# A change to a kernel

A Trainium2 kernel in Tile. Each change is traced through the code before it is run; then its result is given, and at the end why.

## The inputs

From the reference program:

~~~python
kernel_name = 'mk_recurrent_d1_jaxref_r4_6749d9'
~~~

The reference program's inputs, by name, type and shape:

~~~text
L0_attn_x: float32 [8, 512, 512]
L0_attn_Wq: float32 [512, 512]
L0_attn_bq: float32 [512]
L0_attn_Wk: float32 [512, 512]
L0_attn_bk: float32 [512]
L0_attn_Wv: float32 [512, 512]
L0_attn_bv: float32 [512]
L0_attn_Wo: float32 [512, 512]
L0_attn_bo: float32 [512]
L0_ffn_SU_ug: float32 [512]
L0_ffn_SU_dp: float32 [2048]
L0_ffn_Wscale_ug: float32 [4096]
L0_ffn_Wscale_dp: float32 [512]
L0_ffn_W_up: float32 [2048, 512]
L0_ffn_W_gate: float32 [2048, 512]
L0_ffn_W_down: float32 [512, 2048]
~~~

## The kernel

This version passes the check below.

~~~python
from contextlib import ExitStack
import concourse.bass as bass
import concourse.tile as tile
from concourse import mybir
from concourse.masks import make_identity
from concourse._compat import with_exitstack
F32 = mybir.dt.float32
AF = mybir.ActivationFunctionType
ALU = mybir.AluOpType
PSUM = bass.MemoryType.PSUM
DRAM = bass.MemoryType.DRAM
P1, P2, P7, P3, P4, P5, P6 = range(7)
@with_exitstack
def kernel_body(
    ctx: ExitStack,
    tc: tile.TileContext,
    x: bass.AP,
    wq_t: bass.AP,
    wk_t: bass.AP,
    wv_t: bass.AP,
    wo_t: bass.AP,
    wup_t: bass.AP,
    wgate_t: bass.AP,
    wdown_t: bass.AP,
    cols: bass.AP,
    bo: bass.AP,
    wscale_dp: bass.AP,
    out: bass.AP,
):
    nc = tc.nc
    P = 128
    B, L, D = x.shape
    FF = wup_t.shape[1]
    KD = D // P
    NT = L // P
    NF = FF // P
    NG = NF // 2
    EPS = 1e-5
    QSCALE = 32 ** -0.5
    const = ctx.enter_context(tc.tile_pool(name="const", bufs=1))
    xop = ctx.enter_context(tc.tile_pool(name="xop", bufs=1))
    hop = ctx.enter_context(tc.tile_pool(name="hop", bufs=4))
    wpool = ctx.enter_context(tc.tile_pool(name="wpool", bufs=4))
    xin = ctx.enter_context(tc.tile_pool(name="xin", bufs=1))
    keep = ctx.enter_context(tc.tile_pool(name="keep", bufs=1))
    t4 = ctx.enter_context(tc.tile_pool(name="t4", bufs=8))
    snap = ctx.enter_context(tc.tile_pool(name="snap", bufs=6))
    small = ctx.enter_context(tc.tile_pool(name="small", bufs=2))
    ps = ctx.enter_context(tc.tile_pool(name="ps", bufs=2, space=PSUM))
    dram = ctx.enter_context(tc.tile_pool(name="dram", bufs=1, space=DRAM))
    cols_sb = const.tile([P, cols.shape[1]], F32, tag="cols", name="cols_sb")
    offs = {}
    at = 0
    for name, n in (
        ("bq", KD), ("bk", KD), ("bv", KD), ("su_ug", KD),
        ("su_dp", NF), ("w_up", NF), ("w_gate", NF),
    ):
        offs[name] = at
        at += n
    def col(name, i, n=1):
        return cols_sb[:, offs[name] + i : offs[name] + i + n]
    bo_c = const.tile([P, KD], F32, tag="bo_c", name="bo_c")
    wsc_c = const.tile([P, KD], F32, tag="wsc_c", name="wsc_c")
    ident = const.tile([P, P], F32, tag="ident", name="ident")
    had = const.tile([P, P], F32, tag="had", name="had")
    ones = const.tile([P, 1], F32, tag="ones", name="ones")
    su_ug = const.tile([P, KD], F32, tag="su_ug", name="su_ug")
    su_dp = const.tile([P, NF], F32, tag="su_dp", name="su_dp")
    def load_x(b):
        t = xin.tile([P, NT, D], F32, tag="x", name=f"x_{b}")
        nc.sync.dma_start(t, x[b].rearrange("(n p) d -> p n d", p=P))
        return t
    def layernorm(b, xt):
        mv = small.tile([P, NT, 2], F32, tag="mv", name=f"mv_{b}")
        for t in range(NT):
            st = small.tile([P, 6], F32, tag="st", name=f"st_{b}_{t}")
            nc.vector.bn_stats(st, xt[:, t, :])
            nc.vector.bn_aggr(mv[:, t, :], st)
        rstd = small.tile([P, NT], F32, tag="rstd", name=f"rstd_{b}")
        nc.vector.tensor_scalar(rstd, mv[:, :, 1], EPS, None, ALU.add)
        nc.scalar.activation(rstd, rstd, AF.Sqrt)
        nc.vector.reciprocal(rstd, rstd)
        for t in range(NT):
            nc.vector.tensor_scalar(
                xt[:, t, :], xt[:, t, :], mv[:, t, 0:1], rstd[:, t : t + 1],
                ALU.subtract, ALU.mult,
            )
    def transposed(b, xt, xo):
        s = b % 2
        for t in range(NT):
            pt = ps.tile([P, KD, P], F32, tag="t", name=f"pt_{b}_{t}")
            for c in range(KD):
                nc.tensor.transpose(pt[:, c, :], xt[:, t, c * P : (c + 1) * P], ident)
            nc.scalar.copy(
                xo[:, :, 2 * s : 2 * s + 2, t * P : (t + 1) * P].rearrange("p j h t -> p h j t"),
                pt.rearrange("p (h j) t -> p h j t", h=2),
            )
    def encode_tokens(eng, o):
        eng.tensor_tensor(o[..., P5, :], o[..., P7, :], o[..., P1, :], ALU.subtract)
        eng.tensor_tensor(o[..., P6, :], o[..., P3, :], o[..., P5, :], ALU.subtract)
        eng.tensor_tensor(o[..., P4, :], o[..., P2, :], o[..., P6, :], ALU.subtract)
        eng.tensor_tensor(o[..., P7, :], o[..., P3, :], o[..., P7, :], ALU.subtract)
    def encode_weights(eng, w):
        eng.tensor_tensor(w[:, :, P5, :], w[:, :, P7, :], w[:, :, P4, :], ALU.add)
        eng.tensor_tensor(w[:, :, P6, :], w[:, :, P5, :], w[:, :, P1, :], ALU.subtract)
        eng.tensor_tensor(w[:, :, P3, :], w[:, :, P2, :], w[:, :, P6, :], ALU.subtract)
        eng.tensor_tensor(w[:, :, P7, :], w[:, :, P1, :], w[:, :, P7, :], ALU.subtract)
    kept = {}
    def new_w(name):
        return wpool.tile([P, 2, 7, P], F32, tag="w", name=f"w_{name}")
    def keep_w(name, w):
        d = dram.tile([P, 2 * 7 * P], F32, tag=f"d_{name}", name=f"d_{name}")
        nc.sync.dma_start(d, w.rearrange("p j s e -> p (j s e)"))
        kept[name] = d
        return w
    def stream_w(name):
        w = new_w(name)
        nc.sync.dma_start(w.rearrange("p j s e -> p (j s e)"), kept[name])
        return w
    def raw_w(name, src, r0, dr, c0, dc, eng):
        w = new_w(name)
        for a in range(2):
            for b in range(2):
                place = (P1, P2, P7, P4)[2 * a + b]
                nc.sync.dma_start(
                    w[:, :, place, :],
                    src[r0 + b * dr : r0 + b * dr + 2 * P, c0 + a * dc : c0 + a * dc + P].rearrange(
                        "(j p) e -> p j e", p=P
                    ),
                )
        encode_weights(eng, w)
        return keep_w(name, w)
    tail = []
    def step():
        if tail:
            tail.pop(0)()
    def flush():
        while tail:
            step()
    def group(name, ws, os, dst, then, bias=(None, None), late=False):
        n = len(ws)
        def product(p, i, first, ks=None):
            for k in ks or range(n):
                nc.tensor.matmul(
                    p, ws[k][:, i, :], os[k][:, i, :],
                    start=(first and k == 0), stop=(k == n - 1), skip_group_check=True,
                )
        def snapshot(p, what, b):
            s = snap.tile([P, L], F32, tag="s", name=f"{what}_{name}")
            if b is None:
                nc.scalar.copy(s, p)
            else:
                nc.scalar.activation(s, p, AF.Identity, bias=b)
            return s
        px = ps.tile([P, L], F32, tag="px", name=f"px_{name}")
        py = ps.tile([P, L], F32, tag="py", name=f"py_{name}")
        pz = ps.tile([P, L], F32, tag="pz", name=f"pz_{name}")
        if late:
            product(px, P1, True, range(n - 1))
            step()
            product(py, P2, True, range(n - 1))
            flush()
            product(px, P1, True, range(n - 1, n))
            product(py, P2, True, range(n - 1, n))
        else:
            product(px, P1, True)
            product(py, P2, True)
            step()
        sa = snapshot(px, "sa", bias[0])
        nc.vector.tensor_tensor(dst[0], sa, py, ALU.add)
        product(px, P6, False)
        flush()
        sb = snapshot(px, "sb", bias[1])
        product(pz, P7, True)
        product(px, P5, False)
        sc = snapshot(px, "sc", bias[1])
        nc.vector.tensor_tensor(dst[2], sc, pz, ALU.add)
        def last_x():
            product(px, P3, False)
        def last_z():
            product(pz, P4, False)
            nc.vector.tensor_tensor(dst[1], sb, pz, ALU.add)
            then(px)
        tail.extend((last_x, last_z))
    def attention(p, xo, get_w):
        xs = [xo[:, 0], xo[:, 1]]
        cos = []
        def project(m, g, then):
            w = get_w(m, g)
            lo = t4.tile([P, 2, L], F32, tag="t", name=f"{m}lo_{p}_{g}")
            hi = t4.tile([P, 2, L], F32, tag="t", name=f"{m}hi_{p}_{g}")
            b = (col("b" + m, g), col("b" + m, g + 2))
            def whole(px):
                nc.scalar.activation(lo[:, 1], px, AF.Identity, bias=b[0])
                then((lo, hi))
            group(f"{m}_{p}_{g}", [w[:, 0], w[:, 1]], xs, (lo[:, 0], hi[:, 0], hi[:, 1]), whole, b)
        def elu_plus_one(t, name):
            neg = t4.tile([P, 2, L], F32, tag="t", name=f"neg_{name}")
            nc.vector.tensor_scalar(neg, t, 0.0, None, ALU.min)
            nc.scalar.activation(neg, neg, AF.Exp)
            nc.vector.scalar_tensor_tensor(t, t, 0.0, neg, ALU.max, ALU.add)
        def heads(g):
            co = hop.tile([P, 7, L], F32, tag="h", name=f"co_{p}_{g}")
            cos.append(co)
            phi = {}
            def with_k(ks):
                phi["k"] = ks
                for h in range(2):
                    elu_plus_one(ks[h], f"k_{p}_{g}_{h}")
            def with_v(vs):
                ks = phi["k"]
                for h in range(2):
                    nc.gpsimd.tensor_tensor(vs[h], vs[h], ks[h], ALU.mult)
                    for s in range(2):
                        nc.vector.tensor_tensor_scan(
                            ks[h][:, s], ones.to_broadcast([P, L]), vs[h][:, s], 0.0, ALU.mult, ALU.add
                        )
            def with_q(qs):
                ks = phi["k"]
                for h in range(2):
                    elu_plus_one(qs[h], f"q_{p}_{g}_{h}")
                    nc.vector.scalar_tensor_tensor(
                        co[:, h : h + 3 : 2, :], ks[h], QSCALE, qs[h], ALU.mult, ALU.mult
                    )
                encode_tokens(nc.gpsimd, co)
            project("k", g, with_k)
            project("v", g, with_v)
            project("q", g, with_q)
        for g in range(2):
            heads(g)
        return cos
    def project_out(p, co, get_w, s_sb):
        def out_tiles(g):
            w = get_w("o", g)
            b = (bo_c[:, g : g + 1], bo_c[:, g + 2 : g + 3])
            group(
                f"o_{p}_{g}", [w[:, 0], w[:, 1]], co,
                (s_sb[:, g, 0], s_sb[:, g + 2, 0], s_sb[:, g + 2, 1]),
                lambda px: nc.scalar.activation(s_sb[:, g, 1], px, AF.Identity, bias=b[0]), b,
            )
        for g in range(2):
            out_tiles(g)
    def hidden(p, f, xo, get_w):
        xs = [xo[:, 0], xo[:, 1]]
        w = get_w("gate", f)
        lo = t4.tile([P, 2, L], F32, tag="t", name=f"glo_{p}_{f}")
        hi = t4.tile([P, 2, L], F32, tag="t", name=f"ghi_{p}_{f}")
        def with_gate(px):
            nc.scalar.activation(lo[:, 0], lo[:, 0], AF.Silu, scale=col("w_gate", f))
            nc.scalar.activation(lo[:, 1], px, AF.Silu, scale=col("w_gate", f))
            nc.scalar.activation(hi, hi, AF.Silu, scale=col("w_gate", f + NG))
        group(f"gate_{p}_{f}", [w[:, 0], w[:, 1]], xs, (lo[:, 0], hi[:, 0], hi[:, 1]), with_gate)
        w = get_w("up", f)
        ulo = t4.tile([P, 1, L], F32, tag="u", bufs=2, name=f"ulo_{p}_{f}")
        uhi = t4.tile([P, 2, L], F32, tag="t", name=f"uhi_{p}_{f}")
        ho = hop.tile([P, 7, L], F32, tag="h", name=f"ho_{p}_{f}")
        def with_up(px):
            nc.gpsimd.tensor_tensor(ho[:, P1], lo[:, 0], ulo[:, 0], ALU.mult)
            nc.vector.tensor_tensor(ho[:, P7], lo[:, 1], px, ALU.mult)
            nc.gpsimd.tensor_tensor(ho[:, P2 : P3 + 1 : 2], hi, uhi, ALU.mult)
            encode_tokens(nc.gpsimd, ho)
        group(f"up_{p}_{f}", [w[:, 0], w[:, 1]], xs, (ulo[:, 0], uhi[:, 0], uhi[:, 1]), with_up)
        return ho
    def down(p, half, hos, get_w, d_sb):
        def out_tiles(g):
            ws = [get_w("down", (g, 2 * half + k)) for k in range(2)]
            wl = [ws[k // 2][:, k % 2] for k in range(4)]
            if half == 0:
                dst = (d_sb[:, g, 0], d_sb[:, g + 2, 0], d_sb[:, g + 2, 1])
                def then(px):
                    nc.scalar.copy(d_sb[:, g, 1], px)
            else:
                lo = t4.tile([P, 1, L], F32, tag="u", bufs=2, name=f"dlo_{p}_{g}")
                hi = t4.tile([P, 2, L], F32, tag="t", name=f"dhi_{p}_{g}")
                dst = (lo[:, 0], hi[:, 0], hi[:, 1])
                def then(px):
                    nc.vector.tensor_tensor(d_sb[:, g, 1], d_sb[:, g, 1], px, ALU.add)
                    nc.gpsimd.tensor_tensor(d_sb[:, g, 0], d_sb[:, g, 0], lo[:, 0], ALU.add)
                    nc.gpsimd.tensor_tensor(d_sb[:, g + 2], d_sb[:, g + 2], hi, ALU.add)
            group(f"dn_{p}_{half}_{g}", wl, hos, dst, then, late=(g == 0))
        for g in range(2):
            out_tiles(g)
    def finish(p, s_sb, d_sb):
        for o in (0, 2, 1, 3):
            nc.scalar.activation(d_sb[:, o], d_sb[:, o], AF.Silu, scale=wsc_c[:, o : o + 1])
            nc.gpsimd.tensor_tensor(s_sb[:, o], s_sb[:, o], d_sb[:, o], ALU.mult)
        for s in range(2):
            b = 2 * p + s
            for t in range(NT):
                y = small.tile([P, D], F32, tag="y", name=f"y_{b}_{t}")
                nc.sync.dma_start(y, x[b, t * P : (t + 1) * P, :])
                pt = ps.tile([P, KD, P], F32, tag="t", name=f"po_{b}_{t}")
                for o in range(KD):
                    nc.tensor.transpose(pt[:, o, :], s_sb[:, o, s, t * P : (t + 1) * P], ident)
                nc.vector.tensor_tensor(y, y, pt.rearrange("p o t -> p (o t)"), ALU.add)
                nc.sync.dma_start(out[b, t * P : (t + 1) * P, :], y)
    def butterfly(eng, dst, src, h):
        s = src.rearrange("p (a t h) e -> p a t (h e)", t=2, h=h)
        d = dst.rearrange("p (a t h) e -> p a t (h e)", t=2, h=h)
        eng.tensor_tensor(d[:, :, 0], s[:, :, 0], s[:, :, 1], ALU.add)
        eng.tensor_tensor(d[:, :, 1], s[:, :, 0], s[:, :, 1], ALU.subtract)
    def folded_w(name, src, f):
        r = t4.tile([P, KD, 2 * P], F32, tag="t", name=f"r_{name}_{f}")
        r2 = t4.tile([P, KD, 2 * P], F32, tag="t", name=f"r2_{name}_{f}")
        for a in range(2):
            c0 = (a * NG + f) * P
            nc.sync.dma_start(
                r[:, :, a * P : (a + 1) * P], src[:, c0 : c0 + P].rearrange("(c p) e -> p c e", p=P)
            )
        butterfly(nc.vector, r2, r, 2)
        butterfly(nc.vector, r, r2, 1)
        w = new_w(f"{name}_{f}")
        for b in range(2):
            p = ps.tile([P, 2, 2, P], F32, tag="t", name=f"pw_{name}_{f}_{b}")
            nc.tensor.matmul(
                p.rearrange("p j a e -> p (j a e)"), had,
                r[:, 2 * b : 2 * b + 2].rearrange("p c e -> p (c e)"), start=True, stop=True,
            )
            for j in range(2):
                place = (slice(P1, P7 + 1, 2), slice(P2, P4 + 1, 3))[b]
                nc.scalar.activation(
                    w[:, j, place, :], p[:, j], AF.Copy, scale=su_ug[:, 2 * b + j : 2 * b + j + 1]
                )
        encode_weights(nc.vector, w)
        return keep_w(f"{name}_{f}", w)
    wd_f = dram.tile([FF, D], F32, tag="wd_f", name="wd_f")
    def butterflies_down(o):
        rr = keep.tile([P, 2, NF, P], F32, tag="d", name=f"rd_{o}")
        r, r2 = rr[:, 0], rr[:, 1]
        nc.sync.dma_start(r, wdown_t[:, o * P : (o + 1) * P].rearrange("(c p) e -> p c e", p=P))
        butterfly(nc.gpsimd, r2, r, 8)
        butterfly(nc.gpsimd, r, r2, 4)
        butterfly(nc.gpsimd, r2, r, 2)
        butterfly(nc.gpsimd, r, r2, 1)
        return r
    def fold_down(o, r):
        for a in range(NF // 4):
            p = ps.tile([P, 4, P], F32, tag="t", name=f"pwd_{o}_{a}")
            nc.tensor.matmul(
                p.rearrange("p c e -> p (c e)"), had,
                r[:, 4 * a : 4 * a + 4].rearrange("p c e -> p (c e)"), start=True, stop=True,
            )
            nc.vector.tensor_tensor(
                r[:, 4 * a : 4 * a + 4], p,
                su_dp[:, 4 * a : 4 * a + 4].unsqueeze(2).to_broadcast([P, 4, P]), ALU.mult,
            )
        nc.sync.dma_start(wd_f[:, o * P : (o + 1) * P].rearrange("(c p) e -> p c e", p=P), r)
    sources = {"q": wq_t, "k": wk_t, "v": wv_t, "o": wo_t}
    def first_w(m, g):
        if m == "gate":
            return folded_w(m, wgate_t, g)
        if m == "up":
            return folded_w(m, wup_t, g)
        if m == "down":
            og, jp = g
            return raw_w(f"down_{og}_{jp}", wd_f, jp * 2 * P, FF // 2, og * P, 2 * P, nc.gpsimd)
        return raw_w(f"{m}_{g}", sources[m], 0, 2 * P, g * P, 2 * P, nc.gpsimd)
    def later_w(m, g):
        return stream_w(f"down_{g[0]}_{g[1]}" if m == "down" else f"{m}_{g}")
    order = [(m, g) for g in range(2) for m in ("k", "v", "q")]
    for f in range(NG):
        order += [("gate", f), ("up", f)]
        if f == 0:
            order += [("o", 0), ("o", 1)]
        if f % (NG // 2) == NG // 2 - 1:
            order += [("down", (g, 2 * (2 * f // NG) + k)) for g in range(2) for k in range(2)]
    queue = [(p, *key) for p in range(B // 2) for key in order]
    ahead = []
    def ask(n):
        while queue and len(ahead) < n:
            p, m, g = queue.pop(0)
            ahead.append(((m, g), (first_w if p == 0 else later_w)(m, g)))
    def get_w(m, g):
        ask(1)
        key, w = ahead.pop(0)
        assert key == (m, g), (key, m, g)
        ask(2)
        return w
    xs = [load_x(0), load_x(1)]
    nc.sync.dma_start(cols_sb, cols)
    nc.sync.dma_start(bo_c, bo.rearrange("(c p) -> p c", p=P))
    nc.sync.dma_start(wsc_c, wscale_dp.rearrange("(c p) -> p c", p=P))
    make_identity(nc, ident)
    nc.vector.memset(ones, 1.0)
    had2 = const.tile([P, P], F32, tag="had2", name="had2")
    src = ident
    for i in range(7):
        dst = had if i % 2 == 0 else had2
        s = src.rearrange("p (a t h) -> p a t h", t=2, h=1 << i)
        d = dst.rearrange("p (a t h) -> p a t h", t=2, h=1 << i)
        nc.vector.tensor_tensor(d[:, :, 0, :], s[:, :, 0, :], s[:, :, 1, :], ALU.add)
        nc.vector.tensor_tensor(d[:, :, 1, :], s[:, :, 0, :], s[:, :, 1, :], ALU.subtract)
        src = dst
    nc.vector.tensor_scalar(su_ug, col("su_ug", 0, KD), D ** -0.5, None, ALU.mult)
    nc.vector.tensor_tensor(su_dp, col("su_dp", 0, NF), col("w_up", 0, NF), ALU.mult)
    nc.vector.tensor_scalar(wsc_c, wsc_c, FF ** -0.5, None, ALU.mult)
    xo = xop.tile([P, 2, 7, L], F32, tag="xo", name="xo_0")
    for b in range(2):
        layernorm(b, xs[b])
        transposed(b, xs[b], xo)
    for p in range(B // 2):
        encode_tokens(nc.vector, xo)
        co = attention(p, xo, get_w)
        s_sb = keep.tile([P, KD, 2, L], F32, tag="s", name=f"s_{p}")
        more = p + 1 < B // 2
        for half in range(2):
            hos = []
            for k in range(NG // 2):
                hos.append(hidden(p, half * (NG // 2) + k, xo, get_w))
                if half == 0 and k == 0:
                    project_out(p, co, get_w, s_sb)
                if p == 0 and half == 0 and k < 2:
                    for o in (2 * k, 2 * k + 1):
                        fold_down(o, butterflies_down(o))
                if more and half == 1 and k == 0:
                    xs = [load_x(2 * p + 2), load_x(2 * p + 3)]
                if more and half == 1 and k == 1:
                    for s in range(2):
                        layernorm(2 * p + 2 + s, xs[s])
            if more and half == 1:
                xo = xop.tile([P, 2, 7, L], F32, tag="xo", name=f"xo_{p + 1}")
                for s in range(2):
                    transposed(2 * p + 2 + s, xs[s], xo)
            if half == 0:
                d_sb = keep.tile([P, KD, 2, L], F32, tag="d", name=f"d_{p}")
            down(p, half, hos, get_w, d_sb)
        flush()
        finish(p, s_sb, d_sb)
_OUT = (8, 512, 512)
def kernel(**inputs):
    import numpy as np
    import concourse.bacc as bacc
    from concourse.bass_utils import run_bass_kernel_spmd
    a = {k[3:]: np.asarray(v) for k, v in inputs.items()}
    def columns(v):
        return v.reshape(-1, 128).T
    laid = {
        "x": a["attn_x"],
        "wq_t": a["attn_Wq"].T,
        "wk_t": a["attn_Wk"].T,
        "wv_t": a["attn_Wv"].T,
        "wo_t": a["attn_Wo"].T,
        "wup_t": a["ffn_W_up"].T,
        "wgate_t": a["ffn_W_gate"].T,
        "wdown_t": a["ffn_W_down"].T,
        "cols": np.concatenate(
            [
                columns(a[n])
                for n in (
                    "attn_bq", "attn_bk", "attn_bv", "ffn_SU_ug", "ffn_SU_dp", "ffn_Wscale_ug",
                )
            ],
            axis=1,
        ),
        "bo": a["attn_bo"],
        "wscale_dp": a["ffn_Wscale_dp"],
    }
    nc = bacc.Bacc("TRN2", target_bir_lowering=False, num_devices=1)
    arrays, args = {}, []
    for name, v in laid.items():
        v = np.ascontiguousarray(v)
        arrays[f"in_{name}_dram"] = v
        args.append(
            nc.dram_tensor(f"in_{name}_dram", v.shape, mybir.dt.from_np(v.dtype), kind="ExternalInput").ap()
        )
    args.append(nc.dram_tensor("out_0_dram", _OUT, F32, kind="ExternalOutput").ap())
    with tile.TileContext(nc) as tc:
        kernel_body(tc, *args)
    r = run_bass_kernel_spmd(nc, [arrays], core_ids=[0])
    return r.results[0]["out_0_dram"]
~~~

## The check

Each version is built for the chip and then run in the instruction-level simulator with its race detector on. The run must end, and the outputs must be finite and agree with the reference within bounds. A version can fail by a data race, a semaphore race, a deadlock, NaN or inf, wrong values, a read of memory that it has not written, or a refusal by the build. The simulator fills memory that was never written with NaN and refuses most reads of bytes that still belong to an earlier tile. Tile gives a tile its slot at its first write; tiles of one tag take their slots in the order in which the code first writes them, while other ready work may be reordered; a deadlock over slots is found when the kernel is built. The race detector takes semaphore waits and drains, with what follows from them, as order. Queue order serves between TensorE's matmuls and transposes, except in the row-tile case below; on another engine it does not order a compute instruction's write after an earlier compute instruction's read, whatever the distance. It also counts as data races, when nothing orders them, two engines on one PSUM bank and 32-partition quadrant, reads included; two matmuls from different row tiles of one tiling mode into one bank and quadrant; and two Pool instructions in which different Q7 cores both read or both write the same 16 partitions, the cores being counted from each operand's start partition. A wait on an engine's compute instruction covers its earlier compute instructions. Most reads of SBUF or PSUM bytes last written under another tensor's name are refused, padding included.

## Change 1, to the kernel above

~~~diff
--- before.py
+++ after.py
@@ -66,8 +66,9 @@
     ones = const.tile([P, 1], F32, tag="ones", name="ones")
     su_ug = const.tile([P, KD], F32, tag="su_ug", name="su_ug")
     su_dp = const.tile([P, NF], F32, tag="su_dp", name="su_dp")
-    def load_x(b):
-        t = xin.tile([P, NT, D], F32, tag="x", name=f"x_{b}")
+    def load_x(b, t=None):
+        if t is None:
+            t = xin.tile([P, NT, D], F32, tag="x", name=f"x_{b}")
         nc.sync.dma_start(t, x[b].rearrange("(n p) d -> p n d", p=P))
         return t
     def layernorm(b, xt):
@@ -91,10 +92,20 @@
             pt = ps.tile([P, KD, P], F32, tag="t", name=f"pt_{b}_{t}")
             for c in range(KD):
                 nc.tensor.transpose(pt[:, c, :], xt[:, t, c * P : (c + 1) * P], ident)
-            nc.scalar.copy(
-                xo[:, :, 2 * s : 2 * s + 2, t * P : (t + 1) * P].rearrange("p j h t -> p h j t"),
-                pt.rearrange("p (h j) t -> p h j t", h=2),
-            )
+            o = xo[:, :, :, t * P : (t + 1) * P]
+            if s == 0:
+                nc.scalar.copy(
+                    o[:, :, P1 : P2 + 1].rearrange("p j h t -> p h j t"),
+                    pt.rearrange("p (h j) t -> p h j t", h=2),
+                )
+            else:
+                b12, b22 = pt[:, 0:2], pt[:, 2:4]
+                nc.scalar.copy(o[:, :, P3], b22)
+                nc.vector.tensor_tensor(o[:, :, P5], b12, o[:, :, P1], ALU.subtract)
+                nc.vector.tensor_tensor(o[:, :, P6], b22, o[:, :, P5], ALU.subtract)
+                nc.vector.tensor_tensor(o[:, :, P7], o[:, :, P3], b12, ALU.subtract)
+        if s == 1:
+            nc.gpsimd.tensor_tensor(xo[:, :, P4], xo[:, :, P2], xo[:, :, P6], ALU.subtract)
     def encode_tokens(eng, o):
         eng.tensor_tensor(o[..., P5, :], o[..., P7, :], o[..., P1, :], ALU.subtract)
         eng.tensor_tensor(o[..., P6, :], o[..., P3, :], o[..., P5, :], ALU.subtract)
@@ -137,7 +148,7 @@
     def flush():
         while tail:
             step()
-    def group(name, ws, os, dst, then, bias=(None, None), late=False):
+    def group(name, ws, os, dst, then, bias=(None, None), late=False, add=False, done=None):
         n = len(ws)
         def product(p, i, first, ks=None):
             for k in ks or range(n):
@@ -145,13 +156,20 @@
                     p, ws[k][:, i, :], os[k][:, i, :],
                     start=(first and k == 0), stop=(k == n - 1), skip_group_check=True,
                 )
-        def snapshot(p, what, b):
+        def snapshot(p, what, i):
             s = snap.tile([P, L], F32, tag="s", name=f"{what}_{name}")
-            if b is None:
+            b = bias[min(i, 1)]
+            if add:
+                nc.vector.tensor_tensor(s, p, dst[i], ALU.add)
+            elif b is None:
                 nc.scalar.copy(s, p)
             else:
                 nc.scalar.activation(s, p, AF.Identity, bias=b)
             return s
+        def output(i, s, p):
+            nc.vector.tensor_tensor(dst[i], s, p, ALU.add)
+            if done:
+                done(i)
         px = ps.tile([P, L], F32, tag="px", name=f"px_{name}")
         py = ps.tile([P, L], F32, tag="py", name=f"py_{name}")
         pz = ps.tile([P, L], F32, tag="pz", name=f"pz_{name}")
@@ -166,23 +184,23 @@
             product(px, P1, True)
             product(py, P2, True)
             step()
-        sa = snapshot(px, "sa", bias[0])
-        nc.vector.tensor_tensor(dst[0], sa, py, ALU.add)
+        sa = snapshot(px, "sa", 0)
+        output(0, sa, py)
         product(px, P6, False)
         flush()
-        sb = snapshot(px, "sb", bias[1])
+        sb = snapshot(px, "sb", 1)
         product(pz, P7, True)
         product(px, P5, False)
-        sc = snapshot(px, "sc", bias[1])
-        nc.vector.tensor_tensor(dst[2], sc, pz, ALU.add)
+        sc = snapshot(px, "sc", 2)
+        output(2, sc, pz)
         def last_x():
             product(px, P3, False)
+            then(px)
         def last_z():
             product(pz, P4, False)
-            nc.vector.tensor_tensor(dst[1], sb, pz, ALU.add)
-            then(px)
+            output(1, sb, pz)
         tail.extend((last_x, last_z))
-    def attention(p, xo, get_w):
+    def attention(p, xo, get_w, between):
         xs = [xo[:, 0], xo[:, 1]]
         cos = []
         def project(m, g, then):
@@ -228,6 +246,7 @@
             project("q", g, with_q)
         for g in range(2):
             heads(g)
+            between(g)
         return cos
     def project_out(p, co, get_w, s_sb):
         def out_tiles(g):
@@ -261,39 +280,46 @@
             encode_tokens(nc.gpsimd, ho)
         group(f"up_{p}_{f}", [w[:, 0], w[:, 1]], xs, (ulo[:, 0], uhi[:, 0], uhi[:, 1]), with_up)
         return ho
-    def down(p, half, hos, get_w, d_sb):
+    def down(p, half, hos, get_w, s_sb, d_sb):
         def out_tiles(g):
             ws = [get_w("down", (g, 2 * half + k)) for k in range(2)]
             wl = [ws[k // 2][:, k % 2] for k in range(4)]
-            if half == 0:
-                dst = (d_sb[:, g, 0], d_sb[:, g + 2, 0], d_sb[:, g + 2, 1])
-                def then(px):
+            places = ((g, 0), (g + 2, 0), (g + 2, 1))
+            eng = (nc.gpsimd, nc.vector)[g]
+            def gated(o, s):
+                nc.scalar.activation(d_sb[:, o, s], d_sb[:, o, s], AF.Silu, scale=wsc_c[:, o : o + 1])
+                eng.tensor_tensor(s_sb[:, o, s], s_sb[:, o, s], d_sb[:, o, s], ALU.mult)
+            def then(px):
+                if half == 0:
                     nc.scalar.copy(d_sb[:, g, 1], px)
-            else:
-                lo = t4.tile([P, 1, L], F32, tag="u", bufs=2, name=f"dlo_{p}_{g}")
-                hi = t4.tile([P, 2, L], F32, tag="t", name=f"dhi_{p}_{g}")
-                dst = (lo[:, 0], hi[:, 0], hi[:, 1])
-                def then(px):
+                else:
                     nc.vector.tensor_tensor(d_sb[:, g, 1], d_sb[:, g, 1], px, ALU.add)
-                    nc.gpsimd.tensor_tensor(d_sb[:, g, 0], d_sb[:, g, 0], lo[:, 0], ALU.add)
-                    nc.gpsimd.tensor_tensor(d_sb[:, g + 2], d_sb[:, g + 2], hi, ALU.add)
-            group(f"dn_{p}_{half}_{g}", wl, hos, dst, then, late=(g == 0))
+                    gated(g, 1)
+            group(
+                f"dn_{p}_{half}_{g}", wl, hos, [d_sb[:, o, s] for o, s in places], then,
+                late=(g == 0), add=(half == 1), done=(lambda i: gated(*places[i])) if half else None,
+            )
         for g in range(2):
             out_tiles(g)
-    def finish(p, s_sb, d_sb):
-        for o in (0, 2, 1, 3):
-            nc.scalar.activation(d_sb[:, o], d_sb[:, o], AF.Silu, scale=wsc_c[:, o : o + 1])
-            nc.gpsimd.tensor_tensor(s_sb[:, o], s_sb[:, o], d_sb[:, o], ALU.mult)
-        for s in range(2):
-            b = 2 * p + s
+    def load_y(p):
+        ys = {}
+        for s in (1, 0):
+            for h in range(NT // 2):
+                y = t4.tile([P, 2, D], F32, tag="t", name=f"y_{p}_{s}_{h}")
+                nc.sync.dma_start(
+                    y, x[2 * p + s, 2 * h * P : 2 * (h + 1) * P, :].rearrange("(n p) d -> p n d", p=P)
+                )
+                ys[s, h] = y
+        return ys
+    def finish(p, s_sb, ys):
+        for s in (1, 0):
             for t in range(NT):
-                y = small.tile([P, D], F32, tag="y", name=f"y_{b}_{t}")
-                nc.sync.dma_start(y, x[b, t * P : (t + 1) * P, :])
-                pt = ps.tile([P, KD, P], F32, tag="t", name=f"po_{b}_{t}")
+                y = ys[s, t // 2][:, t % 2]
+                pt = ps.tile([P, KD, P], F32, tag="t", name=f"po_{p}_{s}_{t}")
                 for o in range(KD):
                     nc.tensor.transpose(pt[:, o, :], s_sb[:, o, s, t * P : (t + 1) * P], ident)
                 nc.vector.tensor_tensor(y, y, pt.rearrange("p o t -> p (o t)"), ALU.add)
-                nc.sync.dma_start(out[b, t * P : (t + 1) * P, :], y)
+                nc.sync.dma_start(out[2 * p + s, t * P : (t + 1) * P, :], y)
     def butterfly(eng, dst, src, h):
         s = src.rearrange("p (a t h) e -> p a t (h e)", t=2, h=h)
         d = dst.rearrange("p (a t h) e -> p a t (h e)", t=2, h=h)
@@ -325,9 +351,9 @@
         return keep_w(f"{name}_{f}", w)
     wd_f = dram.tile([FF, D], F32, tag="wd_f", name="wd_f")
     def butterflies_down(o):
-        rr = keep.tile([P, 2, NF, P], F32, tag="d", name=f"rd_{o}")
+        rr = keep.tile([P, 2, NF, P], F32, tag="ds"[o % 2], name=f"rd_{o}")
         r, r2 = rr[:, 0], rr[:, 1]
-        nc.sync.dma_start(r, wdown_t[:, o * P : (o + 1) * P].rearrange("(c p) e -> p c e", p=P))
+        nc.scalar.dma_start(r, wdown_t[:, o * P : (o + 1) * P].rearrange("(c p) e -> p c e", p=P))
         butterfly(nc.gpsimd, r2, r, 8)
         butterfly(nc.gpsimd, r, r2, 4)
         butterfly(nc.gpsimd, r2, r, 2)
@@ -376,11 +402,15 @@
         assert key == (m, g), (key, m, g)
         ask(2)
         return w
-    xs = [load_x(0), load_x(1)]
-    nc.sync.dma_start(cols_sb, cols)
-    nc.sync.dma_start(bo_c, bo.rearrange("(c p) -> p c", p=P))
-    nc.sync.dma_start(wsc_c, wscale_dp.rearrange("(c p) -> p c", p=P))
+    xs = [load_x(b, hop.tile([P, 7, D], F32, tag="h", name=f"x_{b}")[:, :NT]) for b in range(2)]
+    nc.scalar.dma_start(cols_sb, cols)
+    nc.scalar.dma_start(bo_c, bo.rearrange("(c p) -> p c", p=P))
+    nc.scalar.dma_start(wsc_c, wscale_dp.rearrange("(c p) -> p c", p=P))
     make_identity(nc, ident)
+    xo = xop.tile([P, 2, 7, L], F32, tag="xo", name="xo_0")
+    for b in range(2):
+        layernorm(b, xs[b])
+        transposed(b, xs[b], xo)
     nc.vector.memset(ones, 1.0)
     had2 = const.tile([P, P], F32, tag="had2", name="had2")
     src = ident
@@ -394,13 +424,20 @@
     nc.vector.tensor_scalar(su_ug, col("su_ug", 0, KD), D ** -0.5, None, ALU.mult)
     nc.vector.tensor_tensor(su_dp, col("su_dp", 0, NF), col("w_up", 0, NF), ALU.mult)
     nc.vector.tensor_scalar(wsc_c, wsc_c, FF ** -0.5, None, ALU.mult)
-    xo = xop.tile([P, 2, 7, L], F32, tag="xo", name="xo_0")
-    for b in range(2):
-        layernorm(b, xs[b])
-        transposed(b, xs[b], xo)
+    rd = {}
+    def between(p, g):
+        if p == 0:
+            for o in (2 * g, 2 * g + 1):
+                fold_down(o, rd[o])
+            if g == 0:
+                for o in (2, 3):
+                    rd[o] = butterflies_down(o)
     for p in range(B // 2):
-        encode_tokens(nc.vector, xo)
-        co = attention(p, xo, get_w)
+        if p == 0:
+            ask(2)
+            for o in (0, 1):
+                rd[o] = butterflies_down(o)
+        co = attention(p, xo, get_w, lambda g: between(p, g))
         s_sb = keep.tile([P, KD, 2, L], F32, tag="s", name=f"s_{p}")
         more = p + 1 < B // 2
         for half in range(2):
@@ -409,9 +446,6 @@
                 hos.append(hidden(p, half * (NG // 2) + k, xo, get_w))
                 if half == 0 and k == 0:
                     project_out(p, co, get_w, s_sb)
-                if p == 0 and half == 0 and k < 2:
-                    for o in (2 * k, 2 * k + 1):
-                        fold_down(o, butterflies_down(o))
                 if more and half == 1 and k == 0:
                     xs = [load_x(2 * p + 2), load_x(2 * p + 3)]
                 if more and half == 1 and k == 1:
@@ -423,9 +457,11 @@
                     transposed(2 * p + 2 + s, xs[s], xo)
             if half == 0:
                 d_sb = keep.tile([P, KD, 2, L], F32, tag="d", name=f"d_{p}")
-            down(p, half, hos, get_w, d_sb)
+            else:
+                ys = load_y(p)
+            down(p, half, hos, get_w, s_sb, d_sb)
         flush()
-        finish(p, s_sb, d_sb)
+        finish(p, s_sb, ys)
 _OUT = (8, 512, 512)
 def kernel(**inputs):
     import numpy as np
~~~

### Trace

1. Inventory of the diff, in order.
   - `load_x` takes an optional tile instead of always allocating from `xin` tag "x".
   - `transposed` writes `xo` encodings directly from PSUM tile `pt`, on ScalarE and VectorE, with P4 on GpSimd.
   - `group` gains `add` and `done`, `snapshot` takes an index, `output(i, s, p)` is new, and `then(px)` moves from `last_z` to `last_x`.
   - `attention` gains `between`.
   - `down` accumulates and gates in `d_sb` and `s_sb`, with no `lo`/`hi` temporaries.
   - `load_y` puts four tiles in `t4` tag "t"; `finish` uses them; `small` tag "y" goes.
   - `butterflies_down` alternates `keep` tags "d" and "s" and loads from the scalar queue.
   - The prologue loads x into `hop` tag "h", moves three DMAs to the scalar queue, and puts the first layernorm earlier.
   - The `p` loop calls `ask(2)`, moves the down folding into attention, and drops `encode_tokens(nc.vector, xo)`.

2. Prologue x tiles. `hop.tile([P, 7, D]...)[:, :NT]` has D = L = 512 and NT = 4, so the tile is the same size as `co`, and planes 0 to 3 are written. Layernorm and the transposes touch only those planes. Four slots take x_0, x_1, co_0_0 and co_0_1. The next, `ho_0_0`, needs x_0's slot, whose last reader is `transposed(0)`, traced long before. No slot cycle arises here.

3. Are the encodings still right? The indices are P1=0, P2=1, P7=2, P3=3, P4=4, P5=5, P6=6. At s = 0 the copy fills planes 0 and 1. At s = 1 the old copy put `pt[:, 0:2]` in P7 and `pt[:, 2:4]` in P3. Now P3 = b22, P5 = b12 − P1, P6 = b22 − P5, P7 = P3 − b12 and P4 = P2 − P6. These equal the four lines of `encode_tokens` term by term. Each VectorE instruction has one PSUM input, `b12` or `b22`, within the one-PSUM-tensor limit that the Trainium skill states on its PSUM page. The GpSimd line has only SBUF operands. ScalarE and VectorE both read `pt`'s bank, but Tile orders same-bank accesses by two engines. This hunk closes on the algebra.

4. `keep` slots. rd_0 and rd_1 take "d" and "s". `between(0, 0)` folds both before rd_2 and rd_3 ask for those slots, and `between(0, 1)` folds these before `s_0` and `d_0` exist. Each rd tile is 2·16·128·4 = 16384 bytes if FF is 2048, equal to `s_0` at 4·2·512·4 = 16384. The traced order gives every slot a release before its next claimant.

5. Weights queue. `ask(2)` at p = 0 makes k_0 and v_0; `get_w("k", 0)` then pops k and refills with q. The order is still that of `order`, so the assert holds. `wd_f` is fully written after `between(0, 1)`, before any `down` weights are requested, which happens in the first FFN half.

6. The moved `then(px)`. The new tail is:
   `def last_x(): product(px, P3, False); then(px)`
   `def last_z(): product(pz, P4, False); output(1, sb, pz)`
   Before, `then` followed the write of `dst[1]`. Does any callback read `dst[1]`? In `project` the destinations are `(lo[:, 0], hi[:, 0], hi[:, 1])`, so `dst[1]` is `hi[:, 0]`. The callback `whole` writes `lo[:, 1]` and calls `then((lo, hi))`, passing the whole of `hi`.

7. The first trip by hand.
   - `group("k_0_0")`: `output(0)` writes klo plane 0 and `output(2)` writes khi plane 1; this is khi's first write and claims its slot. The tail is [last_x, last_z].
   - `group("v_0_0")`: `late` is False, so after its px and py products `step()` pops last_x of k. It issues the P3 product, then `whole`, then `with_k((klo, khi))`.
   - `with_k` at h = 1 calls `elu_plus_one(khi)`. Its first instruction, `nc.vector.tensor_scalar(neg, t, 0.0, None, ALU.min)`, reads both planes of khi.
   - khi plane 0 is written only by `output(1, sb, pz)` in last_z, which runs at `flush()`, after `product(px, P6, False)` of the v group.

   So the read is traced before the write.

8. Can Tile's reordering save it? Tile derives dependencies from the traced order: the later write of khi plane 0 becomes a write after the read, held back until the read is done. No schedule puts the write first. The plane has no earlier writer under khi's name, and nothing else in the code writes it.

9. What do those bytes hold? Earlier `t4` tag "t" users would be `r_` tiles from `folded_w`, or `y` tiles. The queue starts k, v, q, k, v, q, and at this point only k_0, v_0 and q_0 have been asked for, all through `raw_w`, which uses `wpool`. So klo and khi are the first two of eight slots, and khi plane 0 is 512 floats, 2048 bytes per partition, never written. The simulator holds NaN there and the instruction reads it.

10. The same order hurts others. `with_v` multiplies `vs[1]` with plane 0 missing, `with_q` likewise. `with_gate` runs `activation(hi, hi, AF.Silu...)`, and `with_up` reads all of `uhi`. Later trips would meet a reused slot's older tile. In `project_out` and `down` the callbacks touch only `s_sb[:, g, 1]` or `d_sb[:, g, 1]`, plus `gated(g, 1)`, none of which is `dst[1]`; those are fine.

11. `down` with `add`. At half 1, `snapshot` reads px plus `dst[i]`, the half-0 value. `output` then overwrites `dst[i]`, and `gated` follows each write through `done`. For `dst[1]` the snapshot sb precedes `output(1)`. Each plane is gated once, after its own sum. No fault arises there.

12. `load_y` and `finish`. Four y tiles hold half of the eight "t" slots; no "t" tile is claimed in `down` any longer, and `finish` precedes the next pair's claims in code. No slot cycle shows that would stop the build first. Space shrinks, as `small` loses tag "y".

13. Weighing. The prologue, encodings, folding and gating close. The early `then` reads khi plane 0 before any write, on every schedule, in the first attention group. NaN values downstream would be a consequence of that read rather than an independent fault. Forecast: the run is refused on a read of memory never written.

Verdict before the run: it reads memory that it has not written, or goes out of bounds (chance of passing: 2 in 100).

### Result

The version read memory that it had not written, or went out of bounds.

~~~text
RuntimeError: Attempt to read data for sbuf tensor khi_0_0_285 (id: 37) accessed memory that's partially uninitialized
~~~

## Trying a fix

Step 7 found this fault. The refused tensor in the message, `khi_0_0_285` (id 37), is its khi of pair 0, group 0. The words "partially uninitialized" fit plane 0, which still lacks `output(1, sb, pz)` when the callback moved into `last_x` reads it.

~~~diff
--- before.py
+++ after.py
@@ -196,8 +196,8 @@
         def last_x():
             product(px, P3, False)
-            then(px)
         def last_z():
             product(pz, P4, False)
             output(1, sb, pz)
+            then(px)
         tail.extend((last_x, last_z))
     def attention(p, xo, get_w, between):
~~~

All three destinations are now written before `then(px)` in every group, which also mends V, Q, gate and up. The P3 product precedes it as well. In `down`, `done(1)` gates (g+2, 0) and `then` gates (g, 1), so the swap changes no value. No tile or space is added. The four y tiles, the shared rd slots and the direct encodings have not yet run to the end and carry the remaining risk. Chance of passing: 88 in 100.

The patched version passed the check.

The run confirms the cure: with `then(px)` after `output(1, sb, pz)`, the reads come after the write (simulator only; not run on a chip). The order added is needed in `project` and `hidden`. `down` and `project_out` lose the change's early callback, though theirs never touch `dst[1]`; a second callback in `last_x` could serve them. The other hunks passed together, so none is proven alone.

## Why change 1 failed

The deciding rule comes from the check and from Tile's dependencies: a VectorE instruction's read of SBUF memory never written is refused, and a later write of the same bytes is held behind a read traced before it. Before the change, `last_z` protected these lines by writing `dst[1]` ahead of its callback.

A chip would be harmed, by the code: `last_z` afterwards overwrites khi plane 0 with the raw projection, so ELU plus one is lost there (not run).

The trace in hindsight. The forecast was right, by the right cause. Steps 6 and 7 decided it, and the message and the passing run bear them out.

Step 9 is false in "only k_0, v_0 and q_0 have been asked for". `get_w("v", 0)` runs before the v group and its `ask(2)` also fetches `("k", 1)`, so four have been asked for. That one is `raw_w` too and claims no `t4` slot, so the step's conclusion stands.

Steps 7 and 8 are false in saying that nothing but `output(1, sb, pz)` writes khi plane 0. `elu_plus_one` writes it in place through `t`, and `with_v` scans into `ks[h][:, s]`; both come after the faulty read, so the conclusion stands.

Step 12 is false in "no "t" tile is claimed in `down` any longer". In half 0 of pair 0 the `get_w("down", ...)` calls of `down` ask ahead for the next gate and up weights, and `folded_w` takes its `r` and `r2` from tag "t". In half 1, where the y tiles are live, every weight asked for inside `down` is either a down weight or one of the next pair's, and neither takes a "t" tile, so the conclusion stands.

The patched version keeps the prologue, encoding, folding, slot and gating hunks of steps 2 to 5, 11 and 12, which settles for the check as a whole the risk named before its run. No second fault showed; step 10's reads share the cause and are mended by the same move.

To carry over. When a callback moves earlier in a deferred queue, list every plane that each caller's callback reads and find the queued entry that writes it. A callback safe for one caller (`down`) can read an unwritten plane for another (`project`).
